# A change to a kernel

A Trainium2 kernel in Tile for eight cores. Each change is traced through the code before it is run; then its result is given, and at the end why.

## The inputs

From the reference program:

~~~python
kernel_name = 'mk_adaln_d1_jaxref_r4_3e44fa'
_drawn_inputs = setup_float32
def setup_float32(seed: int=0):
    np.random.seed(seed)
    _w = jnp.asarray
    def _L0_attn_setup():
        import jax, jax.numpy as jnp
        import numpy as np
        DIM = 256
        HEADS = 16
        HEAD_DIM = DIM // HEADS
        ROPE_BASE = 500000.0
        SCALE = HEAD_DIM ** (-0.5)
        def _rope_cos_sin(T, dtype=jnp.float32):
            inv_freq = 1.0 / ROPE_BASE ** (jnp.arange(0, HEAD_DIM, 2, dtype=jnp.float32) / HEAD_DIM)
            t = jnp.arange(T, dtype=jnp.float32)
            freqs = t[:, None] * inv_freq[None, :]
            emb = jnp.concatenate([freqs, freqs], axis=-1)
            return (jnp.cos(emb).astype(dtype), jnp.sin(emb).astype(dtype))
        def _rotate_half(x):
            x1, x2 = jnp.split(x, 2, axis=-1)
            return jnp.concatenate([-x2, x1], axis=-1)
        def _apply_rope(x, cos, sin):
            return x * cos + _rotate_half(x) * sin
        key = jax.random.key(0)
        k1, k2, k3 = jax.random.split(key, 3)
        B, T = (4, 1024)
        x = jax.random.normal(k1, (B, T, DIM), dtype=jnp.float32)
        W_qkv = jax.random.normal(k2, (DIM, 3 * DIM), dtype=jnp.float32) * DIM ** (-0.5)
        W_out = jax.random.normal(k3, (DIM, DIM), dtype=jnp.float32) * DIM ** (-0.5)
        return {'x': x, 'W_qkv': W_qkv, 'W_out': W_out}
    _L0_attn_in = _L0_attn_setup()
    def _L0_ffn_setup():
        import jax, jax.numpy as jnp
        import numpy as np
        E = 8
        K = 2
        CF = 1.25
        key = jax.random.key(0)
        kx, kr, kg, ku, kd = jax.random.split(key, 5)
        D, F = (256, 1024)
        x = jax.random.normal(kx, (4, 512, D), dtype=jnp.float32)
        router_w = 0.02 * jax.random.normal(kr, (E, D), dtype=jnp.float32)
        wg = jax.random.normal(kg, (E, D, F), dtype=jnp.float32) / np.sqrt(D)
        wu = jax.random.normal(ku, (E, D, F), dtype=jnp.float32) / np.sqrt(D)
        wd = jax.random.normal(kd, (E, F, D), dtype=jnp.float32) / np.sqrt(F)
        return {'x': x, 'router_w': router_w, 'wg': wg, 'wu': wu, 'wd': wd}
    _L0_ffn_in = _L0_ffn_setup()
    _L0_c = _w((lambda *s: np.random.randn(*s).astype(np.float32) * 0.05)(2, 256))
    _L0_wmod = _w((lambda *s: np.random.randn(*s).astype(np.float32) * 0.05)(256, 6 * 256) * 256 ** (-0.5))
    _d = {'L0_attn_x': _L0_attn_in['x'], 'L0_attn_W_qkv': _L0_attn_in['W_qkv'], 'L0_attn_W_out': _L0_attn_in['W_out'], 'L0_ffn_router_w': _L0_ffn_in['router_w'], 'L0_ffn_wg': _L0_ffn_in['wg'], 'L0_ffn_wu': _L0_ffn_in['wu'], 'L0_ffn_wd': _L0_ffn_in['wd'], 'L0_c': _L0_c, 'L0_wmod': _L0_wmod}
    _x0 = _d['L0_attn_x']
    _d['L0_attn_x'] = jax.random.normal(jax.random.fold_in(jax.random.key(0), 1), (2, 2048, 256), dtype=_x0.dtype)
    del _x0
    return _d
def setup_float32(seed=0):
    import zlib
    import numpy as np
    out = dict(_drawn_inputs(seed))
    spreads = {}
    factors = {'L0_attn_W_qkv': 7.195, 'L0_attn_W_out': 6.558}
    for name, (base, spread) in spreads.items():
        noise = np.random.default_rng([zlib.crc32(name.encode()), seed]).standard_normal(out[name].shape)
        drawn = base * np.exp(spread * noise) if base else spread * noise
        out[name] = jnp.asarray(drawn.astype(out[name].dtype))
    for name, factor in factors.items():
        out[name] = (out[name] * factor).astype(out[name].dtype)
    return out
def setup_inputs():
    return {k: jnp.asarray(v).astype(jnp.bfloat16) for k, v in setup_float32(0).items()}
~~~

## The kernel

This version passes the check below. Parts that the changes do not touch are left out, as marked.

~~~python
import numpy as np
import ml_dtypes
import concourse.bass as bass
from concourse import mybir
from concourse.libnrt import CoreAddress, get_dma_mask_from_physical, logical_to_physical_core_id
BF = mybir.dt.bfloat16
F32 = mybir.dt.float32
U32 = mybir.dt.uint32
I32 = mybir.dt.int32
I16 = mybir.dt.int16
AF = mybir.ActivationFunctionType
ALU = mybir.AluOpType
AX = mybir.AxisListType
G8 = [list(range(8))]
CORES = ("core_a", "core_b", "hbm")
CAP = 640
NTH = 16
NPASS = 5
BIG = 1024.0
MAGIC = 2.0 ** 23
INC0 = 3 * 16 + 4 * 8
def input_shard_spec():
    return {
        "L0_attn_x": ("core_a", ("core_b", "hbm"), None),
        "L0_c": ("core_a", None),
        "L0_ffn_wg": (CORES, None, None),
        "L0_ffn_wu": (CORES, None, None),
        "L0_ffn_wd": (CORES, None, None),
    }
def _const_bf():
    p = np.arange(128)
    ident = np.eye(128)
    upper = (p[:, None] < p[None, :]).astype(np.float64)
    ones = np.ones((128, 128))
    blk = (p[:, None] // 16 == p[None, :] // 16).astype(np.float64)
    iota = np.broadcast_to(p[None, :], (128, 128))
    tcol = np.broadcast_to(np.concatenate([np.repeat(np.arange(4), 8), np.full(32, 3)])[None, :], (128, 64))
    return np.concatenate([ident, upper, ones, blk, iota, tcol], 1).astype(ml_dtypes.bfloat16)
def _const_f32():
    p = np.arange(128)
    ident = np.eye(128)
    prow = p[:, None].astype(np.float64)
    thr = np.broadcast_to(np.arange(1, NTH + 1)[None, :], (128, NTH))
    i8 = np.broadcast_to(np.arange(8)[None, :], (128, 8))
    i5 = np.broadcast_to(np.arange(5)[None, :], (128, 5))
    c1 = np.broadcast_to((np.arange(8)[None, :] * 4 + np.arange(4)[:, None] + 1).reshape(1, 32), (128, 32))
    lo = np.broadcast_to(np.array([0, 0, 1, 2, 3])[None, :], (128, 5))
    hi = np.broadcast_to(np.array([2, 2, 2, 3, 3])[None, :], (128, 5))
    return np.concatenate([ident, prow, thr, i8, i5, c1, lo, hi], 1).astype(np.float32)
def _const_core():
# ... lines 51 to 57 left out
    for r in range(8):
# ... lines 59 to 62 left out
        cT = np.tile(c.T, (8, 1)) * 0.25
        sT = np.tile(s.T, (8, 1)) * 0.25
# ... lines 65 to 67 left out
def kernel(tc, ins, outs):
    nc = tc.nc
    V, S, P, T = nc.vector, nc.scalar, nc.gpsimd, nc.tensor
# ... lines 71 to 76 left out
    hall = nc.dram_tensor("hall", [4096, 256], BF)
    ag = nc.dram_tensor("ag", [5120, 256], BF)
    pool_cm = tc.sbuf_pool(name="sb", bufs=1)
    ps_cm = tc.psum_pool(name="ps", bufs=8)
    with pool_cm as sb, ps_cm as ps:
        def st(shape, dt, name, bufs=None):
            return sb.tile(shape, dt, name=name) if bufs is None else sb.tile(shape, dt, name=name, bufs=bufs)
        def bank(dt=F32, n=512):
            return ps.tile([128, n], dt, tag="bk", name="bk")
# ... lines 86 to 116 left out
        nc.sync.dma_start(out=wd[:], in_=ins["L0_ffn_wd"][0].rearrange("(k p) n -> p k n", p=128))
        ident, upper, ones, blk, iota = (cbf[:, i * 128:(i + 1) * 128] for i in range(5))
        identf = cf[:, 0:128]
        prow = cf[:, 128:129]
# ... lines 121 to 136 left out
        def warm(n, src=None):
            pw = bank()
            for _ in range(n):
                T.matmul(pw[:], wz[:, 0:128], wz[:] if src is None else src, start=True, stop=True)
        warm(10)
        epsb = st([128, 1], F32, "epsb")
# ... lines 143 to 150 left out
        def stats1(t):
            V.bn_stats(stt1[:, t, :], x[:, t, :])
            V.bn_aggr(mv1[:, t, :], stt1[:, t, :])
        def rstd1(h):
            hs = slice(2 * h, 2 * h + 2)
            S.activation(rs1[:, hs], mv1[:, hs, 1], AF.Ln, bias=epsb[:])
            S.activation(rs1[:, hs], rs1[:, hs], AF.Exp, scale=-0.5)
# ... lines 158 to 173 left out
        srep = st([128, 4, 128], BF, "srep")
        P.tensor_copy(srep[:], hl[:].rearrange("p k h -> p (k h)").unsqueeze(2).to_broadcast([128, 4, 128]))
        def mod_T(mT, cols):
            for i, c in enumerate(cols):
                for k in range(2):
                    for h in range(2):
                        T.matmul(mT[:, i:i + 1], wmod[:, k, c:c + 128], hl[:, k, h:h + 1], start=(k + h == 0), stop=(k + h == 2))
# ... lines 181 to 203 left out
        base = st([128, 4, 32], BF, "base")
        P.tensor_scalar(base[:, 0, :], prow.to_broadcast([128, 32]), -128.0, None, op0=ALU.add)
        P.tensor_copy(base[:, 1, :], c1)
        i5x = st([128, 5, 32], BF, "i5x")
        P.tensor_copy(i5x[:], i5.unsqueeze(2).to_broadcast([128, 5, 32]))
        jx = [st([128, NTH, 32], I16, f"jx{i}") for i in range(3)]
        thr_x = thr_m.unsqueeze(2).to_broadcast([128, NTH, 32])
        P.tensor_scalar(jx[0][:], thr_x, float(NTH ** 2), None, op0=ALU.mult)
        P.tensor_scalar(jx[1][:], thr_x, float(NTH), None, op0=ALU.mult)
# ... lines 213 to 255 left out
        def krope(u):
            us = slice(2 * u, 2 * u + 2)
            k4 = ksb[:, us, :].rearrange("p t (h d) -> p t h d", d=16)
            a4 = kt1[:, us, :].rearrange("p t (h d) -> p t h d", d=16)
            b4 = kt2[:, us, :].rearrange("p t (h d) -> p t h d", d=16)
            V.tensor_tensor(b4[:, :, :, 0:8], k4[:, :, :, 8:16], sink[:, us, 0:8].unsqueeze(2).to_broadcast([128, 2, 16, 8]), op=ALU.mult)
            V.tensor_tensor(b4[:, :, :, 8:16], k4[:, :, :, 0:8], sink[:, us, 8:16].unsqueeze(2).to_broadcast([128, 2, 16, 8]), op=ALU.mult)
            V.tensor_tensor(a4, k4, cosk[:, us, :].unsqueeze(2).to_broadcast([128, 2, 16, 16]), op=ALU.mult)
            V.tensor_tensor(kt1[:, us, :], kt1[:, us, :], kt2[:, us, :], op=ALU.add)
            V.tensor_scalar(kt2[:, us, :], kt1[:, us, :], 0.0, None, op0=ALU.min)
        def kexp(u):
            us = slice(2 * u, 2 * u + 2)
            S.activation(kt2[:, us, :], kt2[:, us, :], AF.Exp)
        def kmax(u):
            us = slice(2 * u, 2 * u + 2)
            V.tensor_scalar(kt1[:, us, :], kt1[:, us, :], 0.0, None, op0=ALU.max)
        def kfeat(u):
            us = slice(2 * u, 2 * u + 2)
            V.tensor_tensor(kft[:, us, :], kt1[:, us, :], kt2[:, us, :], op=ALU.add)
# ... lines 275 to 323 left out
        bds = st([128, 2, 8], BF, "bds")
        V.tensor_tensor(bds[:], kvs[:, :, 16:17].to_broadcast([128, 2, 8]), blk[:, 0:128:16].unsqueeze(1).to_broadcast([128, 2, 8]), op=ALU.mult)
        V.tensor_tensor(qf[:, 1, :], qa[:, 1, :], qt[:, 1, :], op=ALU.add)
        for g in range(2):
            V.tensor_tensor(bdk[:, g, :].rearrange("p (h v) -> p h v", v=16), kvs[:, g, 0:16].unsqueeze(1).to_broadcast([128, 8, 16]),
                            blk.rearrange("p (h v) -> p h v", v=16), op=ALU.mult)
        V.scalar_tensor_tensor(gab[:, 0:256], gab[:, 0:256], 0.25, pgs[:, 0:256], op0=ALU.max, op1=ALU.mult)
        wog = st([128, 2, 256], BF, "wog")
        P.tensor_tensor(wog[:], wo[:], gab[:, 0:256].unsqueeze(1).to_broadcast([128, 2, 256]), op=ALU.mult)
        S.copy(modc[:, 4:6], mT2[:, 0:2])
        S.activation(modc[:, 6:8], mT2[:, 2:4], AF.Identity, bias=1.0)
# ... lines 335 to 342 left out
        sbr = st([128, 2, 128], BF, "sbr")
        P.tensor_copy(sbr[:], modc[:, 4:6].unsqueeze(2).to_broadcast([128, 2, 128]))
        sbbc = st([128, 256], BF, "sbbc")
        cbbc = st([128, 256], BF, "cbbc")
# ... lines 347 to 361 left out
        def pa(t):
            return pas[t][:, 0:256]
        pd = bank()
        for t in range(4):
            for g in range(2):
                T.matmul(pd[:, t * 16 + g * 8:t * 16 + g * 8 + 8], qf[:, g, t * 128:(t + 1) * 128], bds[:, g, :], start=True, stop=True)
        pns = [bank(), bank()]
        def pn(t):
            return pns[t // 2][:, (t % 2) * 256:(t % 2) * 256 + 256]
        for t in range(4):
            for g in range(2):
                T.matmul(pn(t)[:, g * 128:(g + 1) * 128], qf[:, g, t * 128:(t + 1) * 128], bdk[:, g, :], start=True, stop=True)
        rden = st([128, 64], F32, "rden")
        V.tensor_scalar(rden[:], pd[:, 0:64], 1e-6, None, op0=ALU.max)
# ... lines 376 to 384 left out
        def rec(t):
            V.reciprocal(rden[:, t * 16:(t + 1) * 16], rden[:, t * 16:(t + 1) * 16])
        rec(0)
        for t in range(4):
            if t < 3:
                rec(t + 1)
            V.tensor_tensor(o_[:, t, :].rearrange("p (h v) -> p h v", v=16), pn(t).rearrange("p (h v) -> p h v", v=16),
                            rden[:, t * 16:(t + 1) * 16].unsqueeze(2).to_broadcast([128, 16, 16]), op=ALU.mult)
        def oTr(t):
            pt = bank(BF, 1024)
            for g in range(2):
                T.transpose(pt[:, g * 128:(g + 1) * 128], o_[:, t, g * 128:(g + 1) * 128], ident)
            S.copy(oT[:, t].rearrange("p g c -> p (g c)"), pt[:, 0:256])
        def wout(t):
            pas.append(bank())
            T.matmul(pa(t), ident, x[:, t, :], start=True, stop=False)
            for g in range(2):
                T.matmul(pa(t), oT[:, t, g, :], wog[:, g, :], start=False, stop=(g == 1))
        oTr(0)
        oTr(1)
# ... lines 405 to 416 left out
        def stats2(t):
            V.bn_stats(stt2[:, t, :], pa(t))
            V.bn_aggr(mv2[:, t, :], stt2[:, t, :])
        def rstd2(h):
            hs = slice(2 * h, 2 * h + 2)
            S.activation(rs2[:, hs], mv2[:, hs, 1], AF.Ln, bias=epsb[:])
            S.activation(rs2[:, hs], rs2[:, hs], AF.Exp, scale=-0.5)
        def norm2(t):
            V.tensor_scalar(h2n[:, t, :], x1[:, t, :], mv2[:, t, 0:1], rs2[:, t:t + 1], op0=ALU.subtract, op1=ALU.mult)
        pl = bank()
        def router(t):
            pt = bank(BF, 1024)
            for k in range(2):
                T.transpose(pt[:, k * 128:(k + 1) * 128], h2n[:, t, k * 128:(k + 1) * 128], ident)
            return pt
        def logits(t):
            for k in range(2):
                T.matmul(pl[:, t * 8:(t + 1) * 8], h2T[:, t, k, :], rTs[:, k, :], start=(k == 0), stop=(k == 1))
        def hcopy(t, pt):
            S.copy(h2T[:, t].rearrange("p k c -> p (k c)"), pt[:, 0:256])
# ... lines 437 to 459 left out
        pts.append(router(3))
        V.tensor_copy(h2T[:, 3].rearrange("p k c -> p (k c)"), pts[3][:, 0:256])
        logits(2)
        logits(3)
        S.activation(rabs[:], gabs[:], AF.Ln)
        S.activation(rabs[:], rabs[:], AF.Exp, scale=-1.0)
        lg = st([128, 4, 8], F32, "lg")
        V.tensor_tensor(lg[:], pl[:, 0:32].rearrange("p (t e) -> p t e", t=4), tie[:].unsqueeze(1).to_broadcast([128, 4, 8]), op=ALU.add)
        mx = st([128, 4, 8], F32, "mx")
        for t in range(4):
            V.max(mx[:, t, :], lg[:, t, :])
        ex = st([128, 4, 9], F32, "ex")
        V.tensor_tensor(ex[:, :, 0:8], lg[:], mx[:, :, 0:1].to_broadcast([128, 4, 8]), op=ALU.subtract)
        V.tensor_tensor(ex[:, :, 8], mx[:, :, 1], mx[:, :, 0], op=ALU.subtract)
        S.activation(ex[:], ex[:], AF.Exp)
        msk = st([128, 4, 8], F32, "msk")
        V.tensor_tensor(msk[:], lg[:], mx[:, :, 1:2].to_broadcast([128, 4, 8]), op=ALU.is_ge)
        den = st([128, 4], F32, "den")
        p12 = st([128, 4], F32, "p12")
        V.tensor_reduce(den[:], ex[:, :, 0:8], axis=AX.X, op=ALU.add)
        V.tensor_scalar(p12[:], ex[:, :, 8], 1.0, None, op0=ALU.add)
        V.scalar_tensor_tensor(den[:], den[:], 1e-6, p12[:], op0=ALU.mult, op1=ALU.add)
        V.tensor_tensor(msk[:], msk[:], ex[:, :, 0:8], op=ALU.mult)
        V.reciprocal(den[:], den[:])
        wsel = st([128, 8, 4], F32, "wsel")
        V.tensor_tensor(wsel[:].rearrange("p e t -> p t e"), msk[:], den[:].unsqueeze(2).to_broadcast([128, 4, 8]), op=ALU.mult)
        w_r = st([128, 8, 4], F32, "w_r")
        with tc.collective(replica_groups=G8, shared_outs=[w_r[:]], sems=1, stream="w") as cc:
            inc = cc.remote_dma_broadcast_einops(w_r[:], wsel[:], remote_sem=cc.sems[0], rearrange="R p S f -> S p R f")
            cc.wait_inc(cc.sems[0], inc, acquire=[w_r[:]])
        order.__exit__(None, None, None)
        iotax = st([128, 128, 32], BF, "iotax")
        z0 = st([128, 1], F32, "z0")
        P.tensor_scalar(z0[:], w_r[:, 0, 0:1], 0.0, None, op0=ALU.mult)
        for cq in range(4):
            S.activation(iotax[:, :, cq * 8:cq * 8 + 8], iota.unsqueeze(2).to_broadcast([128, 128, 8]), AF.Identity, bias=z0[:])
        ev = st([128, 4, 8, 256], BF, "ev")
        scn = st([128, 65], F32, "scn")
        zer = st([128, 64], F32, "zer")
        P.memset(zer[:], 0.0)
        P.memset(scn[:, 0:1], 0.0)
        P.tensor_tensor(h2b[:], h2n[:], cbbc[:].unsqueeze(1).to_broadcast([128, 4, 256]), op=ALU.mult)
        P.tensor_tensor(h2b[:, :, 1:256], h2b[:, :, 1:256], sbbc[:, 1:256].unsqueeze(1).to_broadcast([128, 4, 255]), op=ALU.add)
        sb0 = st([128, 1], F32, "sb0")
        P.tensor_scalar(sb0[:], w_r[:, 0, 0:1], 0.0, sbbc0[:], op0=ALU.mult, op1=ALU.add)
        P.tensor_scalar(h2b[:, :, 0], h2b[:, :, 0], sb0[:], None, op0=ALU.add)
        with tc.collective(replica_groups=G8, shared_outs=[hall[:, :]], sems=1, stream="h") as cc:
            inc = cc.remote_dma_broadcast_einops(hall[:, :], h2b[:], remote_sem=cc.sems[0], repeat="R p t d -> S (R t p) d")
            cc.wait_inc(cc.sems[0], inc, acquire=[hall[:, :]])
        rgate = st([128, 256], F32, "rgate")
        x1g = st([128, 4, 256], F32, "x1g")
        P.tensor_scalar(rabs[:], rabs[:], z0[:], None, op0=ALU.add)
        P.tensor_tensor(rgate[:], rabs[:], pgs[:, 256:512], op=ALU.mult)
        P.tensor_tensor(x1g[:], x1[:], rgate[:].unsqueeze(1).to_broadcast([128, 4, 256]), op=ALU.mult)
        order2 = tc.manual_schedule(engines={mybir.EngineType.PE, mybir.EngineType.DVE})
        order2.__enter__()
        wt = w_r[:].rearrange("p r t -> p t r")
        b4 = base[:].rearrange("p a (t r) -> p a t r", t=4)
        key = st([128, 32], I32, "key")
        dig = [st([128, 32], I16, f"dig{i}") for i in range(NPASS)]
        rem = [st([128, 32], F32, f"rem{i}") for i in range(3)]
        wpos = st([128, 32], BF, "wpos")
        tot = st([128, 1], F32, "tot")
        slk = st([128, 2], F32, "slk")
        sdiag = st([128, 128], BF, "sdiag")
        pw_ = bank()
        pp = bank()
        V.tensor_scalar(key[:].rearrange("p (t r) -> p t r", t=4), wt, float(NTH ** NPASS), None, op0=ALU.mult)
        V.tensor_scalar(dig[0][:], key[:], -127.5, 1.0 / 256, op0=ALU.add, op1=ALU.mult)
        gap = [[lambda: V.tensor_scalar(wpos[:].rearrange("p (t r) -> p t r", t=4), wt, 0.0, None, op0=ALU.is_gt),
                lambda: T.matmul(pw_[:, 0:32], ones, wpos[:], start=True, stop=True)],
               [lambda: V.tensor_reduce(tot[:], pw_[:, 0:32], axis=AX.X, op=ALU.add),
                lambda: V.tensor_scalar(slk[:, 0:1], tot[:], -0.25, MAGIC + CAP / 4, op0=ALU.mult, op1=ALU.add),
                lambda: V.tensor_scalar(slk[:, 1:2], slk[:, 0:1], -MAGIC, 0.0, op0=ALU.add, op1=ALU.max)],
               [lambda: V.tensor_copy(b4[:, 2], wt),
                lambda: V.tensor_scalar(sdiag[:], ident, slk[:, 1:2], None, op0=ALU.mult)],
               [lambda: V.tensor_tensor(b4[:, 3], wt, b4[:, 2], op=ALU.subtract)],
               []]
        for i in range(NPASS):
            cmp_ = st([128, NTH, 32], BF, "cmp", 2)
            pc = bank()
            jt = jx[(0, 1, 2, 1, 2)[i]]
            if i == 4:
                T.matmul(pp[:, 0:64], sdiag[:], tcol, start=True, stop=False)
            for c0, c1_ in ((0, 12), (12, 32)):
                V.tensor_tensor(cmp_[:, :, c0:c1_], dig[i][:, c0:c1_].unsqueeze(1).to_broadcast([128, NTH, c1_ - c0]), jt[:, :, c0:c1_], op=ALU.is_ge)
            for j in range(8):
                T.matmul(pc[:, 0:4 * NTH], ones, cmp_[:, :, 4 * j:4 * j + 4], start=(j == 0), stop=(j == 7))
            for g_ in gap[i]:
                g_()
            cnt = st([128, NTH], F32, "cnt", 2)
            V.tensor_reduce(cnt[:], pc[:, 0:4 * NTH].rearrange("p (b a) -> p b a", b=NTH), axis=AX.X, op=ALU.add)
            kj = st([128, NTH], F32, "kj", 2)
            kk = st([128, 1], F32, "kk", 2)
            V.tensor_scalar(kj[:], cnt[:], float(CAP) + 0.5, 0.0, op0=ALU.is_gt, op1=ALU.add, accum_out=kk[:])
            kx = kk[:].to_broadcast([128, 32])
            if i in (0, 1, 3):
                V.scalar_tensor_tensor(dig[i + 1][:], kx, -float(NTH ** (2 - i) if i < 2 else NTH), dig[i][:], op0=ALU.mult, op1=ALU.add)
            if i < 3:
                V.scalar_tensor_tensor(rem[i][:], kx, -float(NTH ** (4 - i)), (key if i == 0 else rem[i - 1])[:], op0=ALU.mult, op1=ALU.add)
            if i == 2:
                V.tensor_scalar(dig[3][:], rem[2][:], -1.0, 300.0, op0=ALU.max, op1=ALU.min)
        gb16 = st([128, 2, 32], BF, "gb16")
        V.tensor_scalar(gb16[:, 0, :], dig[4][:], kk[:], None, op0=ALU.is_gt)
        V.scalar_tensor_tensor(gb16[:, 1, :], dig[4][:], kk[:], wpos[:], op0=ALU.is_equal, op1=ALU.mult)
        gflat = gb16[:].rearrange("p a c -> p (a c)")
        pp2 = bank()
        T.matmul(pp2[:, 0:64], ones, gflat, start=True, stop=True)
        T.matmul(pp[:, 0:64], upper, gflat, start=False, stop=True)
        V.tensor_tensor_scan(scn[:, 1:65], pp2[:, 0:64], zer[:], 0.0, op0=ALU.add, op1=ALU.add)
        ab = st([128, 2, 32], F32, "ab")
        V.scalar_tensor_tensor(ab[:].rearrange("p a c -> p (a c)"), scn[:, 0:64], -BIG, pp[:, 0:64], op0=ALU.add, op1=ALU.add)
        V.tensor_tensor(ab[:], ab[:], gb16[:], op=ALU.mult)
        posi = st([128, 3, 32], I16, "posi")
        V.scalar_tensor_tensor(posi[:, 0, :], ab[:, 0, :], BIG, ab[:, 1, :], op0=ALU.add, op1=ALU.add)
        V.tensor_scalar(posi[:, 2, :], posi[:, 0, :], 7, None, op0=ALU.logical_shift_right)
        V.tensor_scalar(posi[:, 1, :], posi[:, 0, :], 127, None, op0=ALU.bitwise_and)
        pst = st([128, 8, 4], I32, "pst")
        S.copy(pst[:].rearrange("p r t -> p t r"), posi[:, 0, :].rearrange("p (t r) -> p t r", t=4))
        A = st([128, 128, 32], BF, "A")
        oh5 = st([128, 5, 32], BF, "oh5")
        pay = st([128, 4, 5, 32], BF, "pay")
        pi = bank()
        def build(eng, q):
            cs = slice(q * 8, min(q * 8 + 8, 32 - NP_))
            eng.tensor_tensor(A[:, :, cs], iotax[:, :, cs], posi[:, 1, cs].unsqueeze(1).to_broadcast([128, 128, cs.stop - cs.start]), op=ALU.is_equal)
        NP_ = 4
        posf = st([128, NP_], F32, "posf")
        V.tensor_copy(posf[:], posi[:, 1, 32 - NP_:32])
        Ap = st([128, NP_, 128], BF, "Ap")
        for c in range(NP_):
            P.tensor_scalar(Ap[:, c, :], iota, posf[:, c:c + 1], None, op0=ALU.is_equal)
        V.tensor_tensor(oh5[:], i5x[:], posi[:, 2, :].unsqueeze(1).to_broadcast([128, 5, 32]), op=ALU.is_equal)
        V.tensor_tensor(pay[:], oh5[:].unsqueeze(1).to_broadcast([128, 4, 5, 32]), base[:].unsqueeze(2).to_broadcast([128, 4, 5, 32]), op=ALU.mult)
        build(V, 0)
        build(V, 1)
        build(V, 2)
        build(V, 3)
        for c in range(32):
            T.matmul(pi[:, 0:20], A[:, :, c] if c < 32 - NP_ else Ap[:, c - 32 + NP_, :], pay[:, :, :, c].rearrange("p a b -> p (a b)"), start=(c == 0), stop=(c == 31))
        warm(6)
        inv = st([128, 4, 5], F32, "inv")
        V.tensor_copy(inv[:, 0, :], pi[:, 0:5])
        idg = st([128, 5], I32, "idg")
        V.scalar_tensor_tensor(idg[:], pi[:, 5:10], 128.0, inv[:, 0, :], op0=ALU.mult, op1=ALU.add)
        V.tensor_copy(inv[:, 1:4, :], pi[:, 5:20].rearrange("p (a b) -> p a b", b=5))
        gidx = idg[:].bitcast(U32)
        wsl = st([128, 5], F32, "wsl")
        V.tensor_tensor(wsl[:], inv[:, 2, :], inv[:, 3, :], op=ALU.add)
        emp = st([128, 5], F32, "emp")
        info = st([128, 6], F32, "info")
        info_r = st([128, 8, 6], F32, "info_r")
        tile_of = st([128, 5], I32, "tile_of")
        late = st([128, 5], F32, "late")
        late_h = st([128, 5], F32, "late_h")
        late_t = st([128, 1], F32, "late_t")
        late_s = st([128, 1], BF, "late_s")
        flag = st([128, 1], I32, "flag")
        V.tensor_scalar(emp[:], inv[:, 1, :], 0.5, 8192.0, op0=ALU.is_lt, op1=ALU.mult)
        V.tensor_scalar(tile_of[:], idg[:], 7, 3, op0=ALU.logical_shift_right, op1=ALU.bitwise_and)
        V.scalar_tensor_tensor(info[:, 0:5], inv[:, 1, :], 128.0, inv[:, 0, :], op0=ALU.mult, op1=ALU.add)
        V.tensor_tensor(late[:], tile_of[:], lo_t, op=ALU.is_lt)
        V.tensor_tensor(late_h[:], tile_of[:], hi_t, op=ALU.is_gt)
        V.tensor_tensor(info[:, 0:5], info[:, 0:5], emp[:], op=ALU.add)
        V.tensor_tensor(late[:], late[:], late_h[:], op=ALU.add)
        V.scalar_tensor_tensor(late[:], inv[:, 1, :], 0.5, late[:], op0=ALU.is_gt, op1=ALU.mult)
        V.tensor_reduce(info[:, 5:6], late[:], axis=AX.X, op=ALU.add)
        order2.__exit__(None, None, None)
        hg = [st([128, 256], BF, f"hg{c}") for c in range(5)]
        for c in range(5):
            P.indirect_dma_start(out=hg[c][:], out_offset=None, in_=hall[:, :],
                                 in_offset=bass.IndirectOffsetOnAxis(ap=gidx[:, c:c + 1], axis=0),
                                 bounds_check=4095, oob_is_err=False)
        hgT = st([128, 2, 640], BF, "hgT")
        act = st([128, 8, 640], BF, "act")
        yo = [st([128, 256], BF, f"yo{c}") for c in range(5)]
        acc = st([128, 2, 8, 256], BF, "acc")
        pos_r = st([128, 8, 4], I32, "pos_r")
        sg = [st([128, 256], F32, f"sg{i}") for i in range(4)]
        nsg = [0]
        def load_T(c):
            pt = bank(BF, 1024)
            for k in range(2):
                T.transpose(pt[:, k * 128:(k + 1) * 128], hg[c][:, k * 128:(k + 1) * 128], ident)
            (V.tensor_copy if c == 0 else S.copy)(hgT[:, :, c * 128:(c + 1) * 128], pt[:, 0:256].rearrange("p (k s) -> p k s", k=2))
        def gate_up(f, c0, c1_):
            a, b = c0 * 128, c1_ * 128
            p12_ = bank() if b - a <= 256 else None
            n = b - a
            for h, w in enumerate((wg, wu)):
                for k in range(2):
                    T.matmul(p12_[:, h * 256:h * 256 + n], w[:, k, f * 128:(f + 1) * 128], hgT[:, k, a:b], start=(k == 0), stop=(k == 1))
            s_ = sg[nsg[0] % 4]
            nsg[0] += 1
            S.activation(s_[:, 0:n], p12_[:, 0:n], AF.Silu)
            V.tensor_tensor(act[:, f, a:b], s_[:, 0:n], p12_[:, 256:256 + n], op=ALU.mult)
        def down(c):
            py = bank()
            for f in range(8):
                T.matmul(py[:, 0:256], act[:, f, c * 128:(c + 1) * 128], wd[:, f, :], start=(f == 0), stop=(f == 7))
            V.tensor_scalar(yo[c][:], py[:, 0:256], wsl[:, c:c + 1], None, op0=ALU.mult)
        pcq = st([128, 8, 4], I32, "pcq")
        row = st([128, 4, 8], F32, "row")
        rowx = st([128, 4, 8], F32, "rowx")
        rmin = st([128, 2, 4], F32, "rmin")
        tix = st([128, 2, 4], I32, "tix")
        tixu = tix[:].bitcast(U32)
        tkl = st([128, 3, 8], F32, "tkl")
        oh = st([128, 3, 8, 128], BF, "oh")
        ysum = st([128, 256], F32, "ysum")
        PAIRS = ((3, 0), (3, 1), (4, 1))
        def token_rows():
            V.tensor_scalar(pcq[:], pos_r[:], 7, None, op0=ALU.logical_shift_right)
            rv = row[:].rearrange("p t e -> p e t")
            V.scalar_tensor_tensor(rv, pcq[:], 896.0, pos_r[:], op0=ALU.mult, op1=ALU.add)
            V.scalar_tensor_tensor(row[:], i8.unsqueeze(1).to_broadcast([128, 4, 8]), 128.0, row[:], op0=ALU.mult, op1=ALU.add)
            V.tensor_reduce(rmin[:, 0, :], row[:], axis=AX.X, op=ALU.min)
            V.tensor_tensor(rowx[:], row[:], rmin[:, 0, :].unsqueeze(2).to_broadcast([128, 4, 8]), op=ALU.is_equal)
            V.scalar_tensor_tensor(rowx[:], rowx[:], 8192.0, row[:], op0=ALU.mult, op1=ALU.add)
            V.tensor_reduce(rmin[:, 1, :], rowx[:], axis=AX.X, op=ALU.min)
            V.tensor_copy(tix[:], rmin[:])
        def local_ids():
            for i, (c, b) in enumerate(PAIRS):
                V.tensor_scalar(tkl[:, i, :], info_r[:, :, c], ccf[:, b:b + 1], None, op0=ALU.subtract)
        def one_hot(i, e):
            V.tensor_scalar(oh[:, i, e, :], iota, tkl[:, i, e:e + 1], None, op0=ALU.is_equal)
        def token_gather(t, j, n):
            P.indirect_dma_start(out=gg[:, t, j, :], out_offset=None, in_=ag[0:n * 1024, :],
                                 in_offset=bass.IndirectOffsetOnAxis(ap=tixu[:, j, t:t + 1], axis=0),
                                 bounds_check=n * 1024 - 1, oob_is_err=False)
        out_v = out.rearrange("b s d -> (b s) d").rearrange("(r t p) d -> t p r d", t=4, p=128)
        y = st([128, 4, 256], BF, "y")
        with tc.collective(replica_groups=G8, shared_outs=[acc[:], ev[:], ag[:, :], info_r[:], pos_r[:]], sems=13, stream="c") as cc:
            def exchange(c):
                if c < 3:
                    dst, pat = ag[c * 1024:(c + 1) * 1024, :], "R p d -> S (R p) d"
                else:
                    dst, pat = acc[:, c - 3], "R p d -> S p R d"
                inc = cc.remote_dma_broadcast_einops(dst, yo[c][:], remote_sem=cc.sems[c if c < 4 else 12], repeat=pat, local_sem=cc.sems[9])
                cc.wait_inc(cc.sems[c if c < 4 else 12], inc, acquire=[dst])
            pcs = {}
            def residual(t):
                pcs[t] = bank()
                T.matmul(pcs[t][:, 0:256], identf, x1g[:, t, :], start=True, stop=False)
            def experts(t, i, stop):
                for e in range(8):
                    T.matmul(pcs[t][:, 0:256], oh[:, i, e, :], acc[:, PAIRS[i][0] - 3, e, :], start=False, stop=(stop and e == 7))
            def gathered(t):
                for j in range(2):
                    T.matmul(pcs[t][:, 0:256], ident, gg[:, t, j, :], start=False, stop=(j == 1))
            def finish(t):
                V.tensor_tensor(y[:, t, :], pcs[t][:, 0:256], gab[:, 256:512], op=ALU.mult)
            def combine_v(t):
                V.tensor_tensor(ysum[:], gg[:, t, 0, :], gg[:, t, 1, :], op=ALU.add)
                V.tensor_tensor(ysum[:], ysum[:], gab[:, 256:512], op=ALU.mult)
                V.tensor_tensor(y[:, t, :], ysum[:], x1[:, t, :], op=ALU.add)
            def peer(arm):
                rank = arm.logical % 8
                me = logical_to_physical_core_id(arm.logical, arm.node_id_4)
                root = logical_to_physical_core_id(arm.logical - rank, arm.node_id_4)
                return rank, CoreAddress.from_physical(root), get_dma_mask_from_physical(me, root)
            def send(t, rank, dst, mask):
                cc.remote_dma(ev[:, t, rank, :], y[:, t, :], remote_sem=cc.sems[4 + t], pid=dst.pnc, routing_id=dst.rid,
                              dma_engine_mask=mask, local_sem=cc.sems[8])
            def store(tiles, last):
                for arm in tc.SwitchCoreId([mybir.EngineType.Pool, mybir.EngineType.SP], n=128):
                    rank, dst, mask = peer(arm)
                    if rank == 0:
                        cc.wait_entry_barrier(synchronizes=[])
                        for t in tiles:
                            cc.wait_inc(cc.sems[4 + t], INC0, acquire=[ev[:, t, 1:8, :]])
                            nc.sync.dma_start(out=out_v[t, :, 0, :], in_=y[:, t, :])
                            nc.sync.dma_start(out=out_v[t, :, 1:8, :], in_=ev[:, t, 1:8, :])
                    else:
                        for t in tiles:
                            send(t, rank, dst, mask)
                        if last:
                            cc.wait_inc(cc.sems[8], 4 * bin(mask).count("1"), acquire_for_writing=[y[:]], block_collective=True)
            order3 = tc.manual_schedule(engines={mybir.EngineType.PE, mybir.EngineType.DVE, mybir.EngineType.Activation, mybir.EngineType.Pool})
            order3.__enter__()
            inc = cc.remote_dma_broadcast_einops(pos_r[:], pst[:], remote_sem=cc.sems[11], rearrange="R p S f -> S p R f", local_sem=cc.sems[9])
            cc.wait_inc(cc.sems[11], inc, acquire=[pos_r[:]])
            inc = cc.remote_dma_broadcast_einops(info_r[:], info[:], remote_sem=cc.sems[10], repeat="R p f -> S p R f", local_sem=cc.sems[9])
            cc.wait_inc(cc.sems[10], inc, acquire=[info_r[:]])
            load_T(0)
            warm(1)
            for c in range(5):
                for f in range(8):
                    gate_up(f, c, c + 1)
                    if c < 4 and f == 3:
                        load_T(c + 1)
                    if c and f == 1:
                        down(c - 1)
                        exchange(c - 1)
                        if c == 3:
                            token_gather(0, 1, 2)
                            token_gather(1, 0, 3)
                        if c == 4:
                            token_gather(1, 1, 3)
                            token_gather(2, 0, 3)
                            token_gather(2, 1, 3)
                    if c == 1 and f == 3:
                        token_rows()
                    if c == 1 and f == 5:
                        local_ids()
                    if c == 2 and f == 6:
                        token_gather(0, 0, 2)
                    if c in (2, 3) and f >= 2 and f % 2 == 0:
                        for k in range(4):
                            n = (c - 2) * 12 + (f // 2 - 1) * 4 + k
                            one_hot(n // 8, n % 8)
                    if c == 4 and f == 3:
                        V.tensor_reduce(late_t[:], info_r[:, :, 5], axis=AX.X, op=ALU.add)
                        V.tensor_copy(late_s[:], late_t[:])
                    if c == 4 and f == 5:
                        combine_v(0)
            down(4)
            exchange(4)
            combine_v(1)
            residual(2)
            experts(2, 0, False)
            pl_ = bank()
            T.matmul(pl_[:, 0:1], ones, late_s[:], start=True, stop=True)
            V.tensor_copy(flag[:], pl_[:, 0:1])
            store((0, 1), False)
            residual(3)
            experts(3, 1, False)
            gathered(2)
            finish(2)
            experts(3, 2, True)
            finish(3)
            order3.__exit__(None, None, None)
            store((2, 3), True)
            cc.wait_inc(cc.sems[9], 7 * nc.gpsimd.remote_dma_broadcast_local_sem_inc, acquire_for_writing=[pst[:], info[:]] + [o[:] for o in yo], block_collective=True)
        redo = nc.values_load(flag[0:1, 0:1], engines=[mybir.EngineType.Pool, mybir.EngineType.SP, mybir.EngineType.PE, mybir.EngineType.DVE], min_val=0, max_val=1 << 20)
        with tc.If(redo > 0):
            with tc.collective(replica_groups=G8, shared_outs=[ag[:, :], ev[:]], sems=6, stream="r") as cr:
                for c in (3, 4):
                    dst = ag[c * 1024:(c + 1) * 1024, :]
                    inc = cr.remote_dma_broadcast_einops(dst, yo[c][:], remote_sem=cr.sems[c - 3], repeat="R p d -> S (R p) d")
                    cr.wait_inc(cr.sems[c - 3], inc, acquire=[dst])
                for t in range(4):
                    for j in range(2):
                        token_gather(t, j, 5)
                for t in range(4):
                    residual(t)
                    gathered(t)
                    finish(t)
                    inc = cr.remote_dma_broadcast_einops(ev[:, t], y[:, t, :], remote_sem=cr.sems[2 + t], repeat="R p d -> S p R d")
                    cr.wait_inc(cr.sems[2 + t], inc, acquire=[ev[:, t]])
                    nc.sync.dma_start(out=out_v[t], in_=ev[:, t])
~~~

## The check

Each version is built for the chip and then run in the instruction-level simulator with its race detector on. The run must end, and the outputs must be finite and agree with the reference within bounds. A version can fail by a data race, a semaphore race, a deadlock, NaN or inf, wrong values, a read of memory that it has not written, or a refusal by the build. The simulator fills memory that was never written with NaN and refuses most reads of bytes that still belong to an earlier tile. Tile gives a tile its slot at its first write; tiles of one tag take their slots in the order in which the code first writes them, while other ready work may be reordered; a deadlock over slots is found when the kernel is built. The race detector takes semaphore waits and drains, with what follows from them, as order. Queue order serves between TensorE's matmuls and transposes, except in the row-tile case below; on another engine it does not order a compute instruction's write after an earlier compute instruction's read, whatever the distance. It also counts as data races, when nothing orders them, two engines on one PSUM bank and 32-partition quadrant, reads included; two matmuls from different row tiles of one tiling mode into one bank and quadrant; and two Pool instructions in which different Q7 cores both read or both write the same 16 partitions, the cores being counted from each operand's start partition. A wait on an engine's compute instruction covers its earlier compute instructions. Most reads of SBUF or PSUM bytes last written under another tensor's name are refused, padding included.

## Change 1, to the kernel above

~~~diff
--- before.py
+++ after.py
@@ -657,32 +657,43 @@
             py = bank()
             for f in range(8):
                 T.matmul(py[:, 0:256], act[:, f, c * 128:(c + 1) * 128], wd[:, f, :], start=(f == 0), stop=(f == 7))
-            V.tensor_scalar(yo[c][:], py[:, 0:256], wsl[:, c:c + 1], None, op0=ALU.mult)
+            if c < 4:
+                S.mul(yo[c][:], py[:, 0:256], wsl[:, c:c + 1])
+            else:
+                V.tensor_scalar(yo[c][:], py[:, 0:256], wsl[:, c:c + 1], None, op0=ALU.mult)
         pcq = st([128, 8, 4], I32, "pcq")
         row = st([128, 4, 8], F32, "row")
         rowx = st([128, 4, 8], F32, "rowx")
         rmin = st([128, 2, 4], F32, "rmin")
         tix = st([128, 2, 4], I32, "tix")
         tixu = tix[:].bitcast(U32)
-        tkl = st([128, 3, 8], F32, "tkl")
-        oh = st([128, 3, 8, 128], BF, "oh")
+        tkl = st([128, 3, 8], BF, "tkl")
+        oh = st([128, 3, 128, 8], BF, "oh")
         ysum = st([128, 256], F32, "ysum")
         PAIRS = ((3, 0), (3, 1), (4, 1))
         def token_rows():
+            rv = row[:].rearrange("p t e -> p e t")
             V.tensor_scalar(pcq[:], pos_r[:], 7, None, op0=ALU.logical_shift_right)
-            rv = row[:].rearrange("p t e -> p e t")
+            yield
             V.scalar_tensor_tensor(rv, pcq[:], 896.0, pos_r[:], op0=ALU.mult, op1=ALU.add)
+            yield
             V.scalar_tensor_tensor(row[:], i8.unsqueeze(1).to_broadcast([128, 4, 8]), 128.0, row[:], op0=ALU.mult, op1=ALU.add)
+            yield
             V.tensor_reduce(rmin[:, 0, :], row[:], axis=AX.X, op=ALU.min)
+            yield
             V.tensor_tensor(rowx[:], row[:], rmin[:, 0, :].unsqueeze(2).to_broadcast([128, 4, 8]), op=ALU.is_equal)
+            yield
             V.scalar_tensor_tensor(rowx[:], rowx[:], 8192.0, row[:], op0=ALU.mult, op1=ALU.add)
+            yield
             V.tensor_reduce(rmin[:, 1, :], rowx[:], axis=AX.X, op=ALU.min)
+            yield
             V.tensor_copy(tix[:], rmin[:])
-        def local_ids():
+            yield
             for i, (c, b) in enumerate(PAIRS):
                 V.tensor_scalar(tkl[:, i, :], info_r[:, :, c], ccf[:, b:b + 1], None, op0=ALU.subtract)
-        def one_hot(i, e):
-            V.tensor_scalar(oh[:, i, e, :], iota, tkl[:, i, e:e + 1], None, op0=ALU.is_equal)
+            yield
+        def one_hot(i):
+            V.tensor_tensor(oh[:, i], iotax[:, :, 0:8], tkl[:, i, :].unsqueeze(1).to_broadcast([128, 128, 8]), op=ALU.is_equal)
         def token_gather(t, j, n):
             P.indirect_dma_start(out=gg[:, t, j, :], out_offset=None, in_=ag[0:n * 1024, :],
                                  in_offset=bass.IndirectOffsetOnAxis(ap=tixu[:, j, t:t + 1], axis=0),
@@ -703,7 +714,7 @@
                 T.matmul(pcs[t][:, 0:256], identf, x1g[:, t, :], start=True, stop=False)
             def experts(t, i, stop):
                 for e in range(8):
-                    T.matmul(pcs[t][:, 0:256], oh[:, i, e, :], acc[:, PAIRS[i][0] - 3, e, :], start=False, stop=(stop and e == 7))
+                    T.matmul(pcs[t][:, 0:256], oh[:, i, :, e], acc[:, PAIRS[i][0] - 3, e, :], start=False, stop=(stop and e == 7))
             def gathered(t):
                 for j in range(2):
                     T.matmul(pcs[t][:, 0:256], ident, gg[:, t, j, :], start=False, stop=(j == 1))
@@ -743,6 +754,7 @@
             cc.wait_inc(cc.sems[10], inc, acquire=[info_r[:]])
             load_T(0)
             warm(1)
+            rows = token_rows()
             for c in range(5):
                 for f in range(8):
                     gate_up(f, c, c + 1)
@@ -756,32 +768,30 @@
                             token_gather(1, 0, 3)
                         if c == 4:
                             token_gather(1, 1, 3)
-                            token_gather(2, 0, 3)
-                            token_gather(2, 1, 3)
-                    if c == 1 and f == 3:
-                        token_rows()
-                    if c == 1 and f == 5:
-                        local_ids()
+                    if c == 1:
+                        next(rows)
+                    if c == 2 and f == 0:
+                        next(rows)
                     if c == 2 and f == 6:
                         token_gather(0, 0, 2)
-                    if c in (2, 3) and f >= 2 and f % 2 == 0:
-                        for k in range(4):
-                            n = (c - 2) * 12 + (f // 2 - 1) * 4 + k
-                            one_hot(n // 8, n % 8)
-                    if c == 4 and f == 3:
+                    if (c, f) in ((2, 3), (2, 6), (3, 3)):
+                        one_hot((c - 2) * 2 + f // 6)
+                    if c == 3 and f == 6:
                         V.tensor_reduce(late_t[:], info_r[:, :, 5], axis=AX.X, op=ALU.add)
                         V.tensor_copy(late_s[:], late_t[:])
-                    if c == 4 and f == 5:
+                    if c == 4 and f == 3:
                         combine_v(0)
+                        store((0,), False)
+                        token_gather(2, 0, 3)
             down(4)
             exchange(4)
+            token_gather(2, 1, 3)
             combine_v(1)
             residual(2)
             experts(2, 0, False)
             pl_ = bank()
             T.matmul(pl_[:, 0:1], ones, late_s[:], start=True, stop=True)
             V.tensor_copy(flag[:], pl_[:, 0:1])
-            store((0, 1), False)
             residual(3)
             experts(3, 1, False)
             gathered(2)
@@ -789,7 +799,7 @@
             experts(3, 2, True)
             finish(3)
             order3.__exit__(None, None, None)
-            store((2, 3), True)
+            store((1, 2, 3), True)
             cc.wait_inc(cc.sems[9], 7 * nc.gpsimd.remote_dma_broadcast_local_sem_inc, acquire_for_writing=[pst[:], info[:]] + [o[:] for o in yo], block_collective=True)
         redo = nc.values_load(flag[0:1, 0:1], engines=[mybir.EngineType.Pool, mybir.EngineType.SP, mybir.EngineType.PE, mybir.EngineType.DVE], min_val=0, max_val=1 << 20)
         with tc.If(redo > 0):
~~~

### Trace

1. Hunks in order.
 - `down`: for c<4 the scaled copy from `py` to `yo[c]` moves from VectorE to ScalarE (`S.mul`).
 - `tkl` becomes bf16, and `oh` changes from [3,8,128] to [3,128,8].
 - `token_rows` becomes a generator that also holds the old `local_ids`. `one_hot(i)` does eight experts at once with `iotax[:, :, 0:8]`.
 - `experts`: the stationary operand becomes `oh[:, i, :, e]`.
 - Loop: `next(rows)` calls, new `one_hot` places, `late_t` at c=3 f=6, `combine_v(0)` at c=4 f=3 followed by `store((0,), False)` and `token_gather(2, 0, 3)`.
 - Tail: `token_gather(2, 1, 3)` after `exchange(4)`; the stores split (0) and (1,2,3).

2. `S.mul(yo[c][:], py[:, 0:256], wsl[:, c:c + 1])`. Is the engine allowed? ScalarE reads PSUM fp32 and writes SBUF bf16, and the Trainium skill's ScalarE page gives the scale as an immediate or a per-partition pointer operand. `wsl` is fp32 [128,5], written by `V.tensor_tensor(wsl[:], ...)` long before. A multiply needs no new expensive table. The operand form is legal for the engine; how the helper spells it internally is not printed.

3. Bank of `py`: does moving the reader to ScalarE create a cycle over the eight "bk" slots? Trip c=1, f=1: PE does gate_up(1), then eight matmuls into `py`. ScalarE order is Silu f=0, Silu f=1, mul, Silu f=2. The mul waits only on PE work issued earlier; Silu f=2 follows it and needs its `p12_`, whose slot comes from older tiles read by earlier ScalarE and VectorE instructions. `sg` slot reuse at n-4 waits for an earlier VectorE multiply. Every wait points back, so the order closes. At c=4 f=1, down(3) behaves the same; down(4) keeps VectorE. The bank's next PE writer waits on ScalarE through Tile's tracking of the tile.

4. `exchange(c-1)` reads `yo[c-1]` straight after. Its writer is ScalarE instead of VectorE, under the same name, once per c. The later redo block only reads `yo`. The dependence is through the tile.

5. Generator count. Yields follow: pcq (1), rv (2), row (3), rmin0 (4), rowx equality (5), rowx add (6), rmin1 (7), tix (8), tkl (9). Calls: c=1, f=0..7 gives eight; c=2, f=0 gives the ninth. No call exceeds nine, so no StopIteration. `rv` is defined before first use. `tix` is written at c=1 f=7, and the first gather reading `tixu` is at c=2 f=6. `tkl` is written at c=2 f=0; the first one-hot is at c=2 f=3.
 `pcq` now reads `pos_r` at c=1 f=0 instead of f=3: it follows `cc.wait_inc(cc.sems[11], ..., acquire=[pos_r[:]])`, whose broadcast precedes the loop on Pool and needs nothing from the loop. VectorE may stall there but cannot hold up a peer's send of `pst`.

6. One-hot indices: (2,3) gives 0+0=0; (2,6) gives 0+1=1; (3,3) gives 2+0=2. All three are written before `experts(2, 0)`, `experts(3, 1)` and `experts(3, 2)`.

7. Does bf16 `tkl` alter a match? It holds id minus base, integers from about -4095 up, plus 8192 for empty slots. bf16 holds integers exactly through 256; anything above 127 rounds to at least 128, and negatives stay negative. Values 0..127 are exact, and so is `iota`. No false match appears, and the subtraction itself runs in fp32.

8. `iotax[:, :, 0:8]`: written by `S.activation(iotax[:, :, cq * 8:cq * 8 + 8], iota...to_broadcast([128, 128, 8]), ..., bias=z0[:])` at cq=0, with element [p,s,e]=s plus zero. Nothing overwrites `iotax` later; `build` only reads it. So oh[p,i,s,e] = (s == tkl[p,i,e]), the old value with the last two axes swapped. Shapes are [128,128,8] on all three operands. The consumer `oh[:, i, :, e]` is 128 columns with step 8, the kind of stepped stationary operand that `A[:, :, c]` also forms with step 32; dim 0 remains the partitions. Space: `oh` is 6144 bytes either way and `tkl` shrinks.

9. Early `late_t` at c=3 f=6 reads `info_r`, acquired before the loop. `late_s` then has one reader, the later matmul with `ones`. Closed.

10. `combine_v(0)` at c=4 f=3 needs gg[0,0] and gg[0,1]. The first is gathered at c=2 f=6 from ag[0:2048], after exchange(1) at c=2 f=1; the second at c=3 f=1, same range. Both are issued before. `ysum` is shared with `combine_v(1)` on VectorE; Tile tracks that reuse, and the Tile-made waits cover it.

11. `store((0,), False)` inside the loop. Could rank 0's wait for `cc.sems[4]` at INC0=80 block a peer for ever? Peers send tile 0 after their own combine_v(0), which needs exchanges 0 and 1 from rank 0. On Pool, rank 0 issued exchanges 0..3 before this store. Peers' send(0) precedes their `exchange(4)` in Pool order. So even if the wait occupies Pool, it needs only earlier work. Rank 0 then goes on to exchange(4), which peers await after their send. No cycle.

12. Counts. 3·16+4·8=80 per tile; sems 4..7 one per tile, unchanged. `cc.sems[8]` is waited at 4·popcount in the `last` arm: tile 0 from the first store plus 1, 2, 3 from the second makes four sends. `cc.sems[9]`: pst, info and five exchanges still make 7. No semaphore gains a second producer. The entry-barrier wait still occurs twice in rank 0's arm.

13. y hazards: while send(0) may be reading y[:,0], VectorE writes y[:,1], y[:,2] and y[:,3], disjoint slices. y[:,0] is rewritten only in the redo block, after the wait on sems[8] with `acquire_for_writing=[y[:]]`; rank 0's sync DMAs are Tile-tracked.

14. Gathers for tile 2 now follow the store: `token_gather(2, 0, 3)` and `(2, 1, 3)` read ag[0:3072], complete since exchange(2) at c=3 f=1. exchange(4) writes `acc[:, 1]`, not `ag`. `gathered(2)` comes after both in the tail, so `gg[:, 2]` is written first. Pool's order has no item waiting on `gathered(2)` before the gathers.

15. Tail PSUM: residual(2), pl_, residual(3) are in the old order; the removed store between them held no bank.

16. Weighing: no fault survived. The riskiest new access is the mid-loop store, where rank 0 waits on all peers before exchange(4); it closes on peers issuing send(0) ahead of their own exchange(4). The residual doubts are the pointer scale through `S.mul` and the builder's handling of a core switch amid a manual schedule. The forecast is that the version passes.

Verdict before the run: it passes the check (chance of passing: 82 in 100).

### Result

The version passed the check.

## Why change 1 passed

A near version read memory that it had not written, or went out of bounds:

~~~text
concourse.bass_interp.WorkerFailure: Worker process crashed during simulation: 1 (exit code 1)
Worker 1 raised RuntimeError: Attempt to read data for sbuf tensor y_859 (id: 173) accessed memory that's uninitialized
~~~

From that version to this one:

~~~diff
--- before.py
+++ after.py
@@ -769,6 +769,4 @@
                         if c == 4:
                             token_gather(1, 1, 3)
-                            store((0,), False)
-                            token_gather(2, 0, 3)
                     if c == 1:
                         next(rows)
@@ -784,4 +782,6 @@
                     if c == 4 and f == 3:
                         combine_v(0)
+                        store((0,), False)
+                        token_gather(2, 0, 3)
             down(4)
             exchange(4)
~~~

The easiest place to break was the early send of tile 0. In the passing loop, at `if c == 4 and f == 3:`, `combine_v(0)` comes first; its last line writes `y[:, t, :]` for t=0. Only then does `store((0,), False)` trace `send`, whose source is `y[:, t, :]`, or on rank 0 the `nc.sync.dma_start` from the same slice. The dependence therefore exists, and the read waits for the write.

The near version called `store((0,), False)` in the `if c == 4:` branch at f=1, two trips before `combine_v(0)`. Nothing printed above that point writes `y[:, 0]`: the other writers in the loop and its tail are `combine_v(1)`, `finish(2)` and `finish(3)`, all later and on other slices, and the redo block's `finish(t)`, which does write slice 0, comes later still. Tile tracks accesses as the code issues them, so a read traced before any write has nothing to wait for. The message names a read of sbuf tensor `y_859` in worker 1; the reader is likely rank 0's `nc.sync.dma_start` of tile 0.

The deciding rule is the check's own: memory never written may as a rule not be read. The differing hunks move only `store((0,), False)` and `token_gather(2, 0, 3)`, and only the store reads `y`. On a chip (not run) the send would carry stale bytes as tile 0's result.

The trace in hindsight. The forecast was right. Step 11's "Peers send tile 0 after their own combine_v(0)" holds the deciding order, but as an aside in a deadlock question; no step asked whether `y[:, 0]` is written before the send reads it. Step 16 is false in "rank 0 waits on all peers before exchange(4)": `cc.wait_inc(cc.sems[4 + t], INC0, ...)` has no `block_collective`, so it executes nothing on Pool and holds the later access to `ev[:, t, 1:8, :]`. Step 14 is false in "complete since exchange(2) at c=3 f=1": that is where the exchange is issued; `acquire=[dst]` makes the gather wait for the full count of 16. Steps 2 and 16 left the pointer scale of `S.mul` and the core switch inside the manual schedule open; the pass settles the first for the build and the simulator. The second was no new doubt: in the kernel above `store((0, 1), False)` already stands before `order3.__exit__(None, None, None)`, and that version passes.

To carry over. When a send or store is moved earlier into an unrolled loop, find the line that writes its source slice and check that the code issues that line first, besides checking counts and deadlock.
